# A change to a kernel

A Trainium2 kernel in Tile for eight cores. Each change is traced through the code before it is run; then its result is given, and at the end why.

## The inputs

From the reference program:

~~~python
kernel_name = 'mk_adaln_d1_jaxref_r4_50fd78'
~~~

The reference program's inputs, by name, type and shape, before any split over the cores:

~~~text
L0_attn_x: bfloat16 [8, 1024, 256]
L0_attn_W_q: bfloat16 [256, 256]
L0_attn_W_k: bfloat16 [256, 256]
L0_attn_W_v: bfloat16 [256, 256]
L0_attn_W_o: bfloat16 [256, 256]
L0_attn_W_down_kv: bfloat16 [256, 64]
L0_attn_W_up_k: bfloat16 [64, 256]
L0_attn_W_up_v: bfloat16 [64, 256]
L0_ffn_w_gate: bfloat16 [704, 256]
L0_ffn_w_up: bfloat16 [704, 256]
L0_ffn_w_down: bfloat16 [256, 704]
L0_c: bfloat16 [8, 256]
L0_wmod: bfloat16 [256, 1536]
~~~

## The kernel

This version passes the check below. Lines that stand in the diff are not repeated here, as marked.

~~~python
import numpy as np
from concourse import mybir, bass
F = mybir.dt.float32
B = mybir.dt.bfloat16
R = mybir.dt.float32r
I32 = mybir.dt.int32
AF = mybir.ActivationFunctionType
AX = mybir.AxisListType
OP = mybir.AluOpType
PSUM = bass.MemoryType.PSUM
DRAM = bass.MemoryType.DRAM
S, D, H, HD, DL, INNER = 1024, 256, 16, 16, 64, 704
NT = 8
WIN = 2
NEG = -3.0e38
# ... lines 16 to 24 stand in the diff
    t = np.arange(S)
    Erow = np.exp(0.01 * (t - 511.5)).astype(np.float32)
    d = np.arange(128)
    di, dj = d[:, None], d[None, :]
    Dpp = np.where(di >= dj, 1.0, np.exp(-0.02 * (dj - di))).astype(np.float32)
# ... lines 30 to 38 stand in the diff
        tc.tile_pool(name="pm", bufs=1, space=PSUM) as pm,
# ... lines 40 to 77 stand in the diff
        V.scalar_tensor_tensor(out=sc[:], in0=th[:], scalar=1.0, in1=c[:], op0=OP.add, op1=OP.mult)
        V.tensor_scalar(out=sc[:], in0=sc[:], scalar1=0.5, scalar2=None, op0=OP.mult)
# ... lines 80 to 87 stand in the diff
                T.matmul(pmod[:, j], lhsT=wmod[:, k, j * 128:(j + 1) * 128], rhs=schl[:, k], start=k == 0, stop=k == 1)
# ... lines 89 to 119 stand in the diff
                for i, nme in enumerate(("W_k", "W_v")):
# ... lines 121 to 222 stand in the diff
            V.tensor_scalar(out=scl[:], in0=bm[:], scalar1=float(np.float32(1 / 6)), scalar2=floor, op0=OP.mult, op1=OP.max)
            inv = pool.tile([P, nb], F, name="inv" + tag)
# ... lines 225 to 291 stand in the diff
            pn = ps_misc([16, 128], B)
            T.transpose(pn[:], nm[:], ident[:])
            nmT = wk.tile([16, 128], B, name="nmT")
# ... lines 295 to 365 stand in the diff
                T.transpose(ph[0:w_, i], hq[:, i * 128:i * 128 + w_], ident[:])
            hqT = wk.tile([128, 6, 128], B, name="hqT")
# ... lines 368 to 391 stand in the diff
~~~

## The check

Each version is built for the chip and then run in the instruction-level simulator with its race detector on. The run must end, and the outputs must be finite and agree with the reference within bounds. A version can fail by a data race, a semaphore race, a deadlock, NaN or inf, wrong values, a read of memory that it has not written, or a refusal by the build. The simulator fills memory that was never written with NaN and refuses most reads of bytes that still belong to an earlier tile. Tile gives a tile its slot at its first write; tiles of one tag take their slots in the order in which the code first writes them, while other ready work may be reordered; a deadlock over slots is found when the kernel is built.

## Change 1, to the kernel above

~~~diff
--- before.py
+++ after.py
@@ -16,9 +16,8 @@
 MAGIC = float(1.5 * 2 ** 22)
 def input_shard_spec():
     ax = ("core_a", "core_b", "hbm")
-    return {"L0_attn_x": (ax, None, None), "L0_c": (ax, None)}
-def head(hp):
-    return 2 * (hp % 8) + hp // 8
+    return {"L0_attn_x": (ax, None, None), "L0_c": (ax, None), "L0_ffn_w_gate": (ax, None),
+            "L0_ffn_w_up": (ax, None), "L0_ffn_w_down": (ax, None)}
 def kernel(tc, ins, outs):
     nc = tc.nc
     V, A, G, T, SY = nc.vector, nc.scalar, nc.gpsimd, nc.tensor, nc.sync
@@ -30,9 +29,9 @@
     tabE = nc.inline_tensor(np.stack([1.0 / Erow, Erow]).astype(np.float32).reshape(1, 2, S))
     tabD = nc.inline_tensor(Dpp)
     tabI = nc.inline_tensor(np.eye(128, dtype=np.float32))
+    group = [list(range(8))]
     with (
         tc.tile_pool(name="cst", bufs=1) as cst,
-        tc.tile_pool(name="dr", bufs=1, space=DRAM) as dr,
         tc.tile_pool(name="p1", bufs=2, space=PSUM) as p1,
         tc.tile_pool(name="p2", bufs=2, space=PSUM) as p2,
         tc.tile_pool(name="pav", bufs=1, space=PSUM) as pav,
@@ -40,38 +39,72 @@
     ):
         st_cm = tc.tile_pool(name="st", bufs=1)
         st = st_cm.__enter__()
-        wk = st
         def ps_misc(shape, dt=F):
             return pm.tile(shape, dt, name="misc", tag="misc")
         x = cst.tile([128, NT, D], B, name="x")
-        SY.dma_start(out=x[:], in_=ins["L0_attn_x"][0].rearrange("(t p) d -> p t d", p=128))
+        xin = ins["L0_attn_x"][0].rearrange("(t p) d -> p t d", p=128)
+        SY.dma_start(out=x[:, 0:4], in_=xin[:, 0:4])
+        A.dma_start(out=x[:, 4:8], in_=xin[:, 4:8])
         c = st.tile([128, 2], B, name="c")
-        A.dma_start(out=c[:], in_=ins["L0_c"][0].rearrange("(k p) -> p k", p=128))
+        SY.dma_start(out=c[:], in_=ins["L0_c"][0].rearrange("(k p) -> p k", p=128))
         wmod = st.tile([128, 2, 6 * D], B, name="wmod")
         SY.dma_start(out=wmod[:], in_=ins["L0_wmod"].rearrange("(k p) n -> p k n", p=128))
+        identf = cst.tile([128, 128], F, name="identf")
+        G.dma_start(out=identf[:], in_=tabI[:])
         w4 = {}
-        for i, nme in enumerate(("W_k", "W_v", "W_q", "W_o")):
+        for nme in ("W_k", "W_v", "W_q", "W_o"):
             w = st.tile([128, 2, D], B, name=nme)
-            (A if i < 2 else SY).dma_start(out=w[:], in_=ins["L0_attn_" + nme].rearrange("(k p) n -> p k n", p=128))
+            A.dma_start(out=w[:], in_=ins["L0_attn_" + nme].rearrange("(k p) n -> p k n", p=128))
             w4[nme] = w
         wdn = st.tile([128, 2, DL], B, name="wdn")
-        A.dma_start(out=wdn[:], in_=ins["L0_attn_W_down_kv"].rearrange("(k p) n -> p k n", p=128))
-        wup = st.tile([64, 2, D], B, name="wup")
-        A.dma_start(out=wup[:, 0], in_=ins["L0_attn_W_up_k"][:, :])
-        A.dma_start(out=wup[:, 1], in_=ins["L0_attn_W_up_v"][:, :])
-        identf = cst.tile([128, 128], F, name="identf")
-        G.dma_start(out=identf[:], in_=tabI[:])
-        ident = cst.tile([128, 128], B, name="ident")
-        V.tensor_copy(ident[:], identf[:])
+        SY.dma_start(out=wdn[:], in_=ins["L0_attn_W_down_kv"].rearrange("(k p) n -> p k n", p=128))
+        wup = st.tile([128, 2, D], B, name="wup")
+        for i in range(2):
+            SY.dma_start(out=wup[64 * i:64 * i + 64, 0], in_=ins["L0_attn_W_up_k"][:, :])
+            SY.dma_start(out=wup[64 * i:64 * i + 64, 1], in_=ins["L0_attn_W_up_v"][:, :])
         Dm = cst.tile([128, 128], F, name="Dm")
         G.dma_start(out=Dm[:], in_=tabD[:])
         EE = st.tile([128, 2, S], F, name="EE")
         G.dma_start(out=EE[:], in_=tabE[:].broadcast_to([128, 2, S]))
-        wg = st.tile([88, 2, 8, D], B, name="wg")
-        G.dma_start(out=wg[:, 0], in_=ins["L0_ffn_w_gate"].rearrange("(r p) k -> p r k", p=88))
-        G.dma_start(out=wg[:, 1], in_=ins["L0_ffn_w_up"].rearrange("(r p) k -> p r k", p=88))
-        wd = st.tile([128, 2, INNER], B, name="wd")
-        G.dma_start(out=wd[:], in_=ins["L0_ffn_w_down"].rearrange("(r p) k -> p r k", p=128))
+        wg = st.tile([88, 2, D], B, name="wg")
+        G.dma_start(out=wg[:, 0], in_=ins["L0_ffn_w_gate"][:, :])
+        G.dma_start(out=wg[:, 1], in_=ins["L0_ffn_w_up"][:, :])
+        wd = st.tile([32, INNER], B, name="wd")
+        G.dma_start(out=wd[:], in_=ins["L0_ffn_w_down"][:, :])
+        ident = cst.tile([128, 128], B, name="ident")
+        V.tensor_copy(ident[:], identf[:])
+        halfs = cst.tile([128, NT], F, name="halfs")
+        V.memset(halfs[:], -0.5)
+        QK = [cst.tile([128, 8, S], B, name=f"QK{v}") for v in range(4)]
+        KL, KU, QL, QU = QK
+        KZ = cst.tile([128, 128], B, name="KZ")
+        onesr = st.tile([1, S], B, name="onesr")
+        V.memset(onesr[:], 1.0)
+        V.memset(KZ[:], 0.0)
+        for p in range(2):
+            SY.dma_start(out=KZ[64 * p + 48:64 * p + 49, :], in_=onesr[0:1, 0:128])
+            for v in range(2):
+                SY.dma_start(out=QK[v][64 * p + 48:64 * p + 49], in_=onesr[:].unsqueeze(1).broadcast_to([1, 8, S]))
+        def ln_stats(pool, src, n, tag):
+            sx = pool.tile([128, n, 6], F, name="sx" + tag)
+            mv = pool.tile([128, n, 2], F, name="mv" + tag)
+            for i in range(n):
+                V.bn_stats(out=sx[:, i], in_=src[:, i])
+                V.bn_aggr(out=mv[:, i], in_=sx[:, i])
+            ve = pool.tile([128, n], F, name="ve" + tag)
+            V.tensor_scalar(out=ve[:], in0=mv[:, :, 1], scalar1=1e-5, scalar2=None, op0=OP.add)
+            rs = pool.tile([128, n], F, name="rs" + tag)
+            G.tensor_tensor(out=rs[:], in0=ve[:], in1=halfs[:, 0:n], op=OP.pow)
+            return mv, rs
+        phs = [p2.tile([128, S], F, name="s2", tag="s2") for _ in range(2)]
+        for g in range(2):
+            mv, rs = ln_stats(st, x[:, 4 * g:4 * g + 4], 4, f"a{g}")
+            for i in range(4):
+                tt = 4 * g + i
+                xn = st.tile([128, D], F, name=f"xn{tt % 4}")
+                V.tensor_scalar(out=xn[:], in0=x[:, tt], scalar1=mv[:, i, 0:1], scalar2=rs[:, i:i + 1], op0=OP.subtract, op1=OP.mult)
+                for k in range(2):
+                    T.transpose(phs[k][:, tt * 128:(tt + 1) * 128], xn[:, k * 128:(k + 1) * 128], identf[:])
         th = st.tile([128, 2], F, name="th")
         A.activation(th[:], c[:], AF.Tanh, scale=0.5)
         sc = st.tile([128, 2], F, name="sc")
@@ -80,8 +113,6 @@
         schl = st.tile([128, 2, 2], B, name="schl")
         V.tensor_copy(schl[:, :, 0], sc[:])
         V.tensor_tensor(out=schl[:, :, 1], in0=sc[:], in1=schl[:, :, 0], op=OP.subtract)
-        scb = st.tile([128, 2, 2, 128], B, name="scb")
-        V.tensor_copy(scb[:], schl[:].unsqueeze(3).broadcast_to([128, 2, 2, 128]))
         pmod = ps_misc([128, 4, 2])
         for j in range(4):
             for k in range(2):
@@ -89,31 +120,9 @@
         modT = st.tile([128, 4], F, name="modT")
         V.tensor_reduce(out=modT[:], in_=pmod[:], axis=AX.X, op=OP.add)
         V.tensor_scalar(out=modT[:, 2:4], in0=modT[:, 2:4], scalar1=1.0, scalar2=None, op0=OP.add)
-        modr = cst.tile([128, 4, D], F, name="modr")
-        pmr = p2.tile([128, 4, D], F, name="s2", tag="s2")
-        for n in range(2):
-            for k in range(2):
-                for hl in range(2):
-                    T.matmul(pmr[:, 2 * n:2 * n + 2], lhsT=scb[:, k, hl], rhs=wmod[:, k, 512 + 512 * n:1024 + 512 * n],
-                             start=k == 0 and hl == 0, stop=k == 1 and hl == 1)
-        V.tensor_copy(modr[:], pmr[:])
-        V.tensor_scalar(out=modr[:, 2], in0=modr[:, 2], scalar1=1.0, scalar2=None, op0=OP.add)
-        for g in (0, 3):
-            sg = wk.tile([128, D], F, name="sg")
-            V.tensor_scalar(out=sg[:], in0=modr[:, g], scalar1=0.0, scalar2=2.0, op0=OP.is_ge, op1=OP.mult)
-            ab = wk.tile([128, D], F, name="ab")
-            V.tensor_scalar(out=ab[:], in0=modr[:, g], scalar1=-1.0, scalar2=None, op0=OP.mult)
-            V.tensor_tensor(out=ab[:], in0=ab[:], in1=modr[:, g], op=OP.max)
-            V.tensor_scalar(out=ab[:], in0=ab[:], scalar1=0.25, scalar2=None, op0=OP.max)
-            V.scalar_tensor_tensor(out=modr[:, g], in0=sg[:], scalar=-1.0, in1=ab[:], op0=OP.add, op1=OP.mult)
-        ga, sb_, cb1, gb = (modr[:, i] for i in range(4))
-        wqf = st.tile([128, 2, D], F, name="wqf")
-        V.tensor_copy(wqf[:], w4["W_q"][:])
-        wdnf = st.tile([128, 2, DL], F, name="wdnf")
-        V.tensor_copy(wdnf[:], wdn[:])
-        wupf = st.tile([64, 2, D], F, name="wupf")
-        V.tensor_scalar(out=wupf[:, 0], in0=wup[:, 0], scalar1=0.0625, scalar2=None, op0=OP.mult)
-        V.tensor_copy(wupf[:, 1], wup[:, 1])
+        sahl = st.tile([128, 2, 2], B, name="sahl")
+        V.tensor_copy(sahl[:, :, 0], modT[:, 0:2])
+        V.tensor_tensor(out=sahl[:, :, 1], in0=modT[:, 0:2], in1=sahl[:, :, 0], op=OP.subtract)
         pat = p1.tile([128, 2, D], F, name="s1", tag="s1")
         for mt in range(2):
             for kt in range(2):
@@ -121,102 +130,112 @@
                     T.matmul(pat[:, mt, kt * 128:(kt + 1) * 128], lhsT=w4[nme][:, kt, mt * 128:(mt + 1) * 128], rhs=ident[:],
                              start=i == 0, stop=i == 1)
         AT = st.tile([128, 2, D], F, name="AT")
-        V.tensor_copy(AT[:], pat[:])
-        pb = ps_misc([128, 2, DL])
+        A.copy(AT[:], pat[:])
+        wdnf = st.tile([128, 2, DL], F, name="wdnf")
+        A.copy(wdnf[:], wdn[:])
+        pb = p1.tile([128, 2, DL], F, name="s1", tag="s1")
         for kt in range(2):
             for mt in range(2):
                 T.matmul(pb[:, kt], lhsT=AT[:, mt, kt * 128:(kt + 1) * 128], rhs=wdnf[:, mt], start=mt == 0, stop=mt == 1)
-        Bw = st.tile([128, 2, DL], F, name="Bw")
-        V.tensor_copy(Bw[:], pb[:])
-        wof = cst.tile([128, 2, D], F, name="wof")
-        wo_p = st.tile([128, 2, D], B, name="wo_p")
-        for hp in range(16):
-            h = head(hp)
-            r0 = (hp % 8) * 16
-            G.dma_start(out=wo_p[r0:r0 + 16, hp // 8], in_=ins["L0_attn_W_o"][h * 16:h * 16 + 16, :])
-        V.tensor_tensor(out=wof[:], in0=wo_p[:], in1=ga.unsqueeze(1).broadcast_to([128, 2, D]), op=OP.mult)
-        epsc = cst.tile([128, NT], F, name="epsc")
-        V.memset(epsc[:], -0.5)
-        def ln_stats(src, n, tag):
-            sx = wk.tile([128, n, 6], F, name="sta" + tag)
-            mv = wk.tile([128, n, 2], F, name="mv" + tag)
-            for i in range(n):
-                V.bn_stats(out=sx[:, i], in_=src[:, i])
-                V.bn_aggr(out=mv[:, i], in_=sx[:, i])
-            ve = wk.tile([128, n], F, name="ve" + tag)
-            V.tensor_scalar(out=ve[:], in0=mv[:, :, 1], scalar1=1e-5, scalar2=None, op0=OP.add)
-            rs = wk.tile([128, n], F, name="rs" + tag)
-            G.tensor_tensor(out=rs[:], in0=ve[:], in1=epsc[:, 0:n], op=OP.pow)
-            return mv, rs
-        mv, rs = ln_stats(x, NT, "a")
-        hT = st.tile([128, 2, S], F, name="hT")
-        phs = [p2.tile([128, S], F, name="s2", tag="s2") for _ in range(2)]
-        for tt in range(NT):
-            xn = wk.tile([128, D], F, name="xn")
-            V.tensor_scalar(out=xn[:], in0=x[:, tt], scalar1=mv[:, tt, 0:1], scalar2=rs[:, tt:tt + 1], op0=OP.subtract, op1=OP.mult)
-            for k in range(2):
-                T.transpose(phs[k][:, tt * 128:(tt + 1) * 128], xn[:, k * 128:(k + 1) * 128], identf[:])
+        BB = st.tile([128, 2, 2, 2, DL], B, name="BB")
+        for i in range(2):
+            A.copy(BB[:, 0, :, i], pb[:])
+        for i in range(2):
+            V.tensor_tensor(out=BB[:, 1, :, i], in0=pb[:], in1=BB[:, 0, :, 0], op=OP.subtract)
+        def bb(hl, k):
+            return BB[:, hl, k].rearrange("p a b -> p (a b)")
+        wqp = st.tile([128, 2, 2, 128], B, name="wqp")
+        wupk = st.tile([128, 2, 128], B, name="wupk")
+        for mt in range(2):
+            for k in range(2):
+                V.tensor_copy(wqp[:, k, mt].rearrange("p (pa r pr) -> p pa r pr", pa=2, r=16),
+                              w4["W_q"][:, k, mt * 128:mt * 128 + 128].rearrange("p (pr pa r) -> p pa r pr", pa=2, r=16))
+            V.tensor_scalar(out=wupk[:, mt].rearrange("p (pa r pr) -> p pa r pr", pa=2, r=16),
+                            in0=wup[:, 0, mt * 128:mt * 128 + 128].rearrange("p (pr pa r) -> p pa r pr", pa=2, r=16),
+                            scalar1=0.0625, scalar2=None, op0=OP.mult)
+        pbi = ps_misc([128, 3, 2])
+        for mt in range(2):
+            for k in range(2):
+                T.matmul(pbi[:, mt], lhsT=wqp[:, k, mt], rhs=sahl[:, k], start=k == 0, stop=k == 1)
+        for j in range(2):
+            n = 2 - j
+            for k in range(2):
+                T.matmul(pbi[:, 2, 0:n] if not j else pbi[:, 2, 0:1], lhsT=bb(j, k), rhs=sahl[:, k, 0:n], start=j == 0 and k == 0, stop=j == 1 and k == 1, skip_group_check=True)
+        bia = st.tile([128, 3], F, name="bia")
+        V.tensor_reduce(out=bia[:], in_=pbi[:], axis=AX.X, op=OP.add)
+        hhl = st.tile([128, 2, 2, S], B, name="hhl")
         for k in range(2):
-            A.activation(hT[:, k], phs[k][:], AF.Identity, scale=modT[:, 2 + k:3 + k], bias=modT[:, k:k + 1])
-        latT = st.tile([64, S], F, name="latT")
-        pl = p2.tile([64, S], F, name="s2", tag="s2")
+            A.activation(hhl[:, 0, k], phs[k][:], AF.Copy, scale=modT[:, 2 + k:3 + k])
+            V.scalar_tensor_tensor(out=hhl[:, 1, k], in0=phs[k][:], scalar=modT[:, 2 + k:3 + k], in1=hhl[:, 0, k], op0=OP.mult, op1=OP.subtract)
+        latHL = st.tile([128, S], B, name="latHL")
+        pl = p2.tile([128, S], F, name="s2", tag="s2")
         for n in range(2):
-            for k in range(2):
-                T.matmul(pl[:, n * 512:(n + 1) * 512], lhsT=Bw[:, k], rhs=hT[:, k, n * 512:(n + 1) * 512], start=k == 0, stop=k == 1)
-        A.copy(latT[:], pl[:])
-        scr = [dr.tile([2, 2, 128, S], B, name=f"scr{v}") for v in range(4)]
-        QK = [cst.tile([128, 8, S], B, name=f"QK{v}") for v in range(4)]
-        KL, KU, QL, QU = QK
-        KZ = cst.tile([128, 128], B, name="KZ")
-        onesr = st.tile([1, S], B, name="onesr")
-        V.memset(onesr[:], 1.0)
-        V.memset(KZ[:], 0.0)
-        for v in range(4):
-            G.memset(QK[v][:], 0.0)
-        for p in range(2):
-            SY.dma_start(out=KZ[64 * p + 48:64 * p + 49, :], in_=onesr[0:1, 0:128])
-            for v in range(2):
-                SY.dma_start(out=QK[v][64 * p + 48:64 * p + 49], in_=onesr[:].unsqueeze(1).broadcast_to([1, 8, S]))
-        for isq in range(2):
-            srcs = []
-            for mt in range(2):
+            ns = slice(n * 512, n * 512 + 512)
+            terms = [(bh, hl, k) for hl in range(2) for bh in range(2) for k in range(2) if not (bh and hl)]
+            for i, (bh, hl, k) in enumerate(terms):
+                T.matmul(pl[:, ns], lhsT=bb(bh, k), rhs=hhl[:, hl, k, ns], start=i == 0, stop=i == 5)
+        A.activation(latHL[:], pl[:], AF.Identity, bias=bia[:, 2:3])
+        V.scalar_tensor_tensor(out=latHL[64:128], in0=pl[64:128], scalar=bia[64:128, 2:3], in1=latHL[64:128], op0=OP.add, op1=OP.subtract)
+        seq = 0
+        for mt in range(2):
+            for isq in range(2):
                 pq = p2.tile([128, S], F, name="s2", tag="s2")
                 for n in range(2):
+                    ns = slice(n * 512, n * 512 + 512)
                     if isq:
-                        for k in range(2):
-                            T.matmul(pq[:, n * 512:(n + 1) * 512], lhsT=wqf[:, k, mt * 128:(mt + 1) * 128], rhs=hT[:, k, n * 512:(n + 1) * 512],
-                                     start=k == 0, stop=k == 1)
+                        for i in range(4):
+                            T.matmul(pq[:, ns], lhsT=wqp[:, i % 2, mt], rhs=hhl[:, i // 2, i % 2, ns], start=i == 0, stop=i == 3)
                     else:
-                        T.matmul(pq[:, n * 512:(n + 1) * 512], lhsT=wupf[:, 0, mt * 128:(mt + 1) * 128], rhs=latT[:, n * 512:(n + 1) * 512],
-                                 start=True, stop=True)
-                srcs.append(pq)
-            for lu in range(2):
-                v = 2 * isq + lu
-                e = (lu if isq else 1 - lu)
-                tmp = wk.tile([128, 2, S], F, name="tmp")
-                hi = wk.tile([128, 2, S], B, name="hi")
-                lo = wk.tile([128, 2, S], B, name="lo")
-                for mt in range(2):
-                    V.tensor_tensor(out=tmp[:, mt], in0=srcs[mt][:], in1=EE[:, e], op=OP.mult)
-                    A.copy(hi[:, mt], tmp[:, mt])
-                    (G if mt else V).tensor_tensor(out=lo[:, mt], in0=tmp[:, mt], in1=hi[:, mt], op=OP.subtract)
-                SY.dma_start(out=scr[v][0].rearrange("m p s -> p m s"), in_=hi[:])
-                SY.dma_start(out=scr[v][1].rearrange("m p s -> p m s"), in_=lo[:])
-                order = (0, 0, 1) if isq else (0, 1, 0)
-                for p in range(2):
-                    for g in range(3):
-                        src = scr[v][order[g]].rearrange("m (pr pa r) s -> pa r (m pr) s", pa=2, r=16)[p]
-                        (SY if g % 2 else A).dma_start(out=QK[v][64 * p + 16 * g:64 * p + 16 * g + 16], in_=src)
+                        T.matmul(pq[:, ns], lhsT=wupk[:, mt], rhs=latHL[:, ns], start=True, stop=True)
+                for lu in range(2):
+                    v = 2 * isq + lu
+                    e = lu if isq else 1 - lu
+                    tmp = st.tile([128, S], F, name="tmp", bufs=2)
+                    hi = st.tile([128, S], B, name="hi", bufs=3)
+                    lo = st.tile([128, S], B, name="lo", bufs=3)
+                    if isq:
+                        V.scalar_tensor_tensor(out=tmp[:], in0=pq[:], scalar=bia[:, mt:mt + 1], in1=EE[:, e], op0=OP.add, op1=OP.mult)
+                    else:
+                        V.tensor_tensor(out=tmp[:], in0=pq[:], in1=EE[:, e], op=OP.mult)
+                    A.copy(hi[:], tmp[:])
+                    (G if lu else V).tensor_tensor(out=lo[:], in0=tmp[:], in1=hi[:], op=OP.subtract)
+                    parts = (hi, hi, lo) if isq else (hi, lo, hi)
+                    for pa in range(2):
+                        for g in (0, 2, 1) if not isq else (0, 1, 2):
+                            src = parts[g][64 * pa:64 * pa + 64, :]
+                            seq += 1
+                            (SY, A)[seq % 2].dma_start(out=QK[v][64 * pa + 16 * g:64 * pa + 16 * g + 16, 4 * mt:4 * mt + 4], in_=src)
         Vt = cst.tile([128, NT, H, 33], B, name="Vt")
         G.memset(Vt[:, :, :, 32], 1.0)
         for kb in range(NT):
             pv = p1.tile([128, D], F, name="s1", tag="s1")
-            T.matmul(pv[:], lhsT=latT[:, kb * 128:(kb + 1) * 128], rhs=wupf[:, 1], start=True, stop=True)
+            T.matmul(pv[:], lhsT=latHL[:, kb * 128:(kb + 1) * 128], rhs=wup[:, 1], start=True, stop=True)
             pvh = pv[:].rearrange("p (h e) -> p h e", e=16)
             A.copy(Vt[:, kb, :, 0:16], pvh)
             V.tensor_tensor(out=Vt[:, kb, :, 16:32], in0=pvh, in1=Vt[:, kb, :, 0:16], op=OP.subtract)
-        def fp4(xin, P, nb, out, tag, down, pool, floor=1e-12):
-            N = nb * 16
+        scb = st.tile([128, 2, 2, 128], B, name="scb")
+        V.tensor_copy(scb[:], schl[:].unsqueeze(3).broadcast_to([128, 2, 2, 128]))
+        modr = cst.tile([128, 4, D], F, name="modr")
+        for n in range(2):
+            pmr = p1.tile([128, 2, D], F, name="s1", tag="s1")
+            for k in range(2):
+                for hl in range(2):
+                    T.matmul(pmr[:], lhsT=scb[:, k, hl], rhs=wmod[:, k, 512 + 512 * n:1024 + 512 * n],
+                             start=k == 0 and hl == 0, stop=k == 1 and hl == 1)
+            A.copy(modr[:, 2 * n:2 * n + 2], pmr[:])
+        V.tensor_scalar(out=modr[:, 2], in0=modr[:, 2], scalar1=1.0, scalar2=None, op0=OP.add)
+        for g in (0, 3):
+            sg = st.tile([128, D], F, name="sg")
+            V.tensor_scalar(out=sg[:], in0=modr[:, g], scalar1=0.0, scalar2=2.0, op0=OP.is_ge, op1=OP.mult)
+            ab = st.tile([128, D], F, name="ab")
+            V.tensor_scalar(out=ab[:], in0=modr[:, g], scalar1=-1.0, scalar2=None, op0=OP.mult)
+            V.tensor_tensor(out=ab[:], in0=ab[:], in1=modr[:, g], op=OP.max)
+            V.tensor_scalar(out=ab[:], in0=ab[:], scalar1=0.25, scalar2=None, op0=OP.max)
+            V.scalar_tensor_tensor(out=modr[:, g], in0=sg[:], scalar=-1.0, in1=ab[:], op0=OP.add, op1=OP.mult)
+        ga, sb_, cb1, gb = (modr[:, i] for i in range(4))
+        wof = cst.tile([128, 2, D], F, name="wof")
+        G.tensor_tensor(out=wof[:], in0=w4["W_o"][:], in1=ga.unsqueeze(1).broadcast_to([128, 2, D]), op=OP.mult)
+        def fp4(xin, P, nb, out, tag, pool, E1, down=False, floor=1e-12):
             bm = pool.tile([P, nb], F, name="bm" + tag)
             V.tensor_reduce(out=bm[:], in_=xin, axis=AX.X, op=OP.max, apply_absolute_value=True)
             scl = pool.tile([P, nb], F, name="scl" + tag)
@@ -225,67 +244,83 @@
             V.reciprocal(out=inv[:], in_=scl[:])
             if down:
                 V.tensor_scalar(out=inv[:], in0=inv[:], scalar1=float(1 - 2.0 ** -21), scalar2=None, op0=OP.mult)
-            xn_ = pool.tile([P, nb, 16], F, name="xq" + tag)
-            V.tensor_tensor(out=xn_[:], in0=xin, in1=inv[:].unsqueeze(2).broadcast_to([P, nb, 16]), op=OP.mult)
+            xs = pool.tile([P, nb, 16], F, name="xs" + tag)
+            E1.tensor_tensor(out=xs[:], in0=xin, in1=inv[:].unsqueeze(2).broadcast_to([P, nb, 16]), op=OP.mult)
             mg = pool.tile([P, nb, 16], F, name="mg" + tag)
-            V.tensor_scalar(out=mg[:].bitcast(I32), in0=xn_[:].bitcast(I32), scalar1=0x7F800000, scalar2=None, op0=OP.bitwise_and)
+            V.tensor_scalar(out=mg[:].bitcast(I32), in0=xs[:].bitcast(I32), scalar1=0x7F800000, scalar2=None, op0=OP.bitwise_and)
             V.tensor_scalar(out=mg[:], in0=mg[:], scalar1=1.0, scalar2=MAGIC, op0=OP.max, op1=OP.mult)
-            V.tensor_tensor(out=xn_[:], in0=xn_[:], in1=mg[:], op=OP.add)
-            V.tensor_tensor(out=xn_[:], in0=xn_[:], in1=mg[:], op=OP.subtract)
-            V.tensor_tensor(out=out, in0=xn_[:], in1=scl[:].unsqueeze(2).broadcast_to([P, nb, 16]), op=OP.mult)
-        gu = cst.tile([128, 2, 2, INNER], R, name="gu")
+            E1.tensor_tensor(out=xs[:], in0=xs[:], in1=mg[:], op=OP.add)
+            E1.tensor_tensor(out=xs[:], in0=xs[:], in1=mg[:], op=OP.subtract)
+            E1.tensor_tensor(out=out, in0=xs[:], in1=scl[:].unsqueeze(2).broadcast_to([P, nb, 16]), op=OP.mult)
+        def blk(ap):
+            return ap.rearrange("p (b e) -> p b e", e=16)
+        guS = st.tile([128, 2, 2, 88], R, name="guS")
         for m in range(2):
-            for r in range(8):
-                wq_ = wk.tile([88, D], F, name="wq_")
-                fp4(wg[:, m, r].rearrange("p (b e) -> p b e", e=16), 88, 16, wq_[:].rearrange("p (b e) -> p b e", e=16), "w", True, wk)
-                pw = ps_misc([128, 2, 88])
-                for k in range(2):
-                    T.transpose(pw[:, k], wq_[:, k * 128:(k + 1) * 128], identf[0:88, 0:88])
-                A.copy(gu[:, m, :, r * 88:(r + 1) * 88], pw[:])
+            wq_ = st.tile([88, D], F, name="wq_")
+            fp4(blk(wg[:, m]), 88, 16, blk(wq_[:]), "w", st, G, True)
+            pw = ps_misc([128, 2, 88])
+            for k in range(2):
+                T.transpose(pw[:, k], wq_[:, k * 128:(k + 1) * 128], identf[0:88, 0:88])
+            A.copy(guS[:, m], pw[:])
+        wdS = st.tile([128, 6, 32], B, name="wdS")
+        wq_ = st.tile([32, INNER], F, name="wdq")
+        fp4(blk(wd[:]), 32, 44, blk(wq_[:]), "d", st, G, True)
+        pw = ps_misc([128, 6, 32])
+        for i in range(6):
+            w_ = min(128, INNER - i * 128)
+            T.transpose(pw[0:w_, i], wq_[:, i * 128:i * 128 + w_], identf[0:32, 0:32])
+        V.memset(wdS[64:128, 5], 0.0)
+        V.tensor_copy(wdS[:, 0:5], pw[:, 0:5])
+        V.tensor_copy(wdS[0:64, 5], pw[0:64, 5])
+        gu = cst.tile([128, 8, 2, 2, 88], R, name="gu")
+        wdR = st.tile([128, 8, 6, 32], B, name="wdR")
+        with tc.collective(replica_groups=group, shared_outs=[gu[:], wdR[:]], sems=2) as cc:
+            cc.remote_dma_broadcast_einops(gu[:].rearrange("p r m k n -> p r (m k n)"), guS[:].rearrange("p m k n -> p (m k n)"),
+                                           remote_sem=cc.sems[0], repeat="R p f -> S p R f")
+            cc.remote_dma_broadcast_einops(wdR[:].rearrange("p r i n -> p r (i n)"), wdS[:].rearrange("p i n -> p (i n)"),
+                                           remote_sem=cc.sems[1], repeat="R p f -> S p R f")
+            cc.wait_inc(cc.sems[0], 16, acquire=[gu[:]])
+            cc.wait_inc(cc.sems[1], 16, acquire=[wdR[:]])
         wdT = cst.tile([128, 6, D], B, name="wdT")
-        for r in range(2):
-            wq_ = wk.tile([128, INNER], F, name="wdq")
-            fp4(wd[:, r].rearrange("p (b e) -> p b e", e=16), 128, 44, wq_[:].rearrange("p (b e) -> p b e", e=16), "d", True, wk)
-            for i in range(6):
-                w_ = min(128, INNER - i * 128)
-                pw = ps_misc([128, 128])
-                T.transpose(pw[0:w_], wq_[:, i * 128:i * 128 + w_], identf[:])
-                V.scalar_tensor_tensor(out=wdT[0:w_, i, r * 128:(r + 1) * 128], in0=pw[0:w_], scalar=0.5, in1=gb[0:w_, r * 128:(r + 1) * 128], op0=OP.mult, op1=OP.mult)
-        outl = cst.tile([128, NT, D], B, name="outl")
+        for r in range(8):
+            rc = slice(32 * r, 32 * r + 32)
+            V.scalar_tensor_tensor(out=wdT[:, :, rc], in0=wdR[:, r], scalar=0.5, in1=gb[:, rc].unsqueeze(1).broadcast_to([128, 6, 32]), op0=OP.mult, op1=OP.mult)
         st_cm.__exit__(None, None, None)
         wk_cm = tc.tile_pool(name="wk", bufs=2, reuse_waits="tile")
         wk = wk_cm.__enter__()
-        pt_cm = tc.tile_pool(name="pt", bufs=4, reuse_waits="tile")
-        ptp = pt_cm.__enter__()
-        def pass1(qt):
-            sd = wk.tile([128, H, 128], F, name="sd")
-            md = wk.tile([128, H], F, name="md")
-            mo = wk.tile([128, H], F, name="mo")
+        p1st = {}
+        def pass1_diag(qt, g):
+            if g == 0:
+                p1st[qt] = (wk.tile([128, 8, 2, 128], F, name="sd"), wk.tile([128, H], F, name="md"), wk.tile([128, H], F, name="mo"))
+            sd, md, mo = p1st[qt]
             qs = slice(qt * 128, qt * 128 + 128)
-            for p in range(2):
-                r = slice(64 * p, 64 * p + 64)
-                for g in range(2):
-                    pd = p1.tile([128, 4, 128], F, name="s1", tag="s1")
-                    for j in range(4):
-                        T.matmul(pd[:, j], lhsT=QL[r, 4 * g + j, qs], rhs=KL[r, 4 * g + j, qs], start=True, stop=True)
-                    hs = slice(8 * p + 4 * g, 8 * p + 4 * g + 4)
-                    V.tensor_tensor(out=sd[:, hs], in0=pd[:], in1=Dm[:].unsqueeze(1).broadcast_to([128, 4, 128]), op=OP.mult)
-                    V.tensor_reduce(out=md[:, hs], in_=sd[:, hs], axis=AX.X, op=OP.max)
+            pds = [p1.tile([128, 4, 128], F, name="s1", tag="s1") for _ in range(2)]
+            for j in range(4):
+                for p in range(2):
+                    r = slice(64 * p, 64 * p + 48)
+                    T.matmul(pds[p][:, j], lhsT=QL[r, 4 * g + j, qs], rhs=KL[r, 4 * g + j, qs], start=True, stop=True)
+            for p in range(2):
+                V.tensor_tensor(out=sd[:, 4 * g:4 * g + 4, p], in0=pds[p][:], in1=Dm[:].unsqueeze(1).broadcast_to([128, 4, 128]), op=OP.mult)
+            V.tensor_reduce(out=md[:, 8 * g:8 * g + 8], in_=sd[:, 4 * g:4 * g + 4], axis=AX.X, op=OP.max)
+        def pass1_off(qt, pr):
+            sd, md, mo = p1st[qt]
+            qs = slice(qt * 128, qt * 128 + 128)
             lo_b, hi_b = max(0, qt - WIN), min(NT - 1, qt + WIN)
-            for pr in range(8):
-                for p in range(2):
-                    r = slice(64 * p, 64 * p + 64)
-                    po = p1.tile([128, 512], F, name="s1", tag="s1")
-                    n = 0
-                    if qt > lo_b:
-                        w_ = (qt - lo_b) * 128
-                        T.matmul(po[:, 0:w_], lhsT=QL[r, pr, qs], rhs=KL[r, pr, lo_b * 128:qt * 128], start=True, stop=True)
-                        n = w_
-                    if hi_b > qt:
-                        w_ = (hi_b - qt) * 128
-                        T.matmul(po[:, n:n + w_], lhsT=QU[r, pr, qs], rhs=KU[r, pr, (qt + 1) * 128:(hi_b + 1) * 128], start=True, stop=True)
-                        n += w_
-                    V.tensor_reduce(out=mo[:, 8 * p + pr:8 * p + pr + 1], in_=po[:, 0:n], axis=AX.X, op=OP.max)
+            pos = [p1.tile([128, 512], F, name="s1", tag="s1") for _ in range(2)]
+            wl, wh = (qt - lo_b) * 128, (hi_b - qt) * 128
+            for p in range(2):
+                r = slice(64 * p, 64 * p + 48)
+                if wl:
+                    T.matmul(pos[p][:, 0:wl], lhsT=QL[r, pr, qs], rhs=KL[r, pr, lo_b * 128:qt * 128], start=True, stop=True)
+            for p in range(2):
+                r = slice(64 * p, 64 * p + 48)
+                if wh:
+                    T.matmul(pos[p][:, wl:wl + wh], lhsT=QU[r, pr, qs], rhs=KU[r, pr, (qt + 1) * 128:(hi_b + 1) * 128], start=True, stop=True)
+            for p in range(2):
+                V.tensor_reduce(out=mo[:, 2 * pr + p:2 * pr + p + 1], in_=pos[p][:, 0:wl + wh], axis=AX.X, op=OP.max)
+        def pass1_end(qt):
+            sd, md, mo = p1st[qt]
+            qs = slice(qt * 128, qt * 128 + 128)
             nm = wk.tile([128, H], B, name="nm")
             V.tensor_tensor(out=mo[:], in0=mo[:], in1=md[:], op=OP.max)
             V.tensor_scalar(out=nm[:], in0=mo[:], scalar1=-1.0, scalar2=None, op0=OP.mult)
@@ -295,71 +330,90 @@
             V.tensor_copy(nmT[:], pn[:])
             for p in range(2):
                 for i, q in enumerate((QL, QU)):
-                    (SY if i else G).dma_start(out=q[64 * p + 48:64 * p + 49, :, qs], in_=nmT[8 * p:8 * p + 8, :])
-            return sd
-        def pass2(qt, sd):
+                    SY.dma_start(out=q[64 * p + 48:64 * p + 49, :, qs], in_=nmT[:].rearrange("(a b) q -> b a q", b=2)[p])
+        p2st = {}
+        def pass2_scores(qt, pr):
+            sd = p1st[qt][0]
             qs = slice(qt * 128, qt * 128 + 128)
-            o = wk.tile([128, H, 16], F, name="o")
-            for p in range(2):
-                r = slice(64 * p, 64 * p + 64)
-                av = pav.tile([128, 8, 33], F, name="av")
-                for pr in range(8):
-                    hp = 8 * p + pr
-                    s2 = p2.tile([128, NT, 128], F, name="s2", tag="s2")
-                    T.matmul(s2[:, qt], lhsT=sd[:, hp], rhs=identf[:], is_transpose=True, start=True, stop=False, skip_group_check=True)
-                    T.matmul(s2[:, qt], lhsT=KZ[r], rhs=QL[r, pr, qs], start=False, stop=True, skip_group_check=True)
-                    for kb in range(NT):
-                        if kb == qt:
-                            continue
-                        kk, qq = (KL, QL) if kb < qt else (KU, QU)
-                        T.matmul(s2[:, kb], lhsT=kk[r, pr, kb * 128:(kb + 1) * 128], rhs=qq[r, pr, qs], start=True, stop=True, skip_group_check=True)
-                    pT = ptp.tile([128, NT, 128], B, name="pT")
-                    A.activation(pT[:], s2[:], AF.Exp)
-                    for kb in range(NT):
-                        T.matmul(av[:, pr], lhsT=pT[:, kb], rhs=Vt[:, kb, head(hp)], start=kb == 0, stop=kb == NT - 1)
+            ss = [p2.tile([128, NT, 128], F, name="s2", tag="s2") for _ in range(2)]
+            for p in range(2):
+                T.matmul(ss[p][:, qt], lhsT=sd[:, pr, p], rhs=identf[:], is_transpose=True, start=True, stop=False, skip_group_check=True)
+            for p in range(2):
+                r = slice(64 * p, 64 * p + 49)
+                T.matmul(ss[p][:, qt], lhsT=KZ[r], rhs=QL[r, pr, qs], start=False, stop=True, skip_group_check=True)
+            for kb in range(NT):
+                if kb == qt:
+                    continue
+                kk, qq = (KL, QL) if kb < qt else (KU, QU)
+                for p in range(2):
+                    r = slice(64 * p, 64 * p + 49)
+                    T.matmul(ss[p][:, kb], lhsT=kk[r, pr, kb * 128:(kb + 1) * 128], rhs=qq[r, pr, qs], start=True, stop=True, skip_group_check=True)
+            pts = []
+            for p in range(2):
+                pT = wk.tile([128, NT, 128], B, name="pT", bufs=4)
+                A.activation(pT[:], ss[p][:], AF.Exp)
+                pts.append(pT)
+            return pts
+        def pass2_av(qt, pr, pts):
+            if pr == 0:
+                p2st[qt] = wk.tile([128, H, 16], F, name="o")
+            o = p2st[qt]
+            if pr % 4 == 0:
+                p2st["av"] = pav.tile([128, 8, 33], F, name="av")
+            av = p2st["av"]
+            for p in range(2):
+                j = 2 * (pr % 4) + p
+                for kb in range(NT):
+                    T.matmul(av[:, j], lhsT=pts[p][:, kb], rhs=Vt[:, kb, 2 * pr + p], start=kb == 0, stop=kb == NT - 1)
+            if pr % 4 == 3:
                 rin = wk.tile([128, 8], F, name="rin")
                 V.reciprocal(out=rin[:], in_=av[:, :, 32])
                 oo = wk.tile([128, 8, 16], F, name="oo")
                 V.tensor_reduce(out=oo[:], in_=av[:, :, 0:32].rearrange("p h (two e) -> p h e two", two=2), axis=AX.X, op=OP.add)
-                V.tensor_tensor(out=o[:, 8 * p:8 * p + 8], in0=oo[:], in1=rin[:].unsqueeze(2).broadcast_to([128, 8, 16]), op=OP.mult)
-            return o
-        def tail(qt, o):
+                V.tensor_tensor(out=o[:, 2 * pr - 6:2 * pr + 2], in0=oo[:], in1=rin[:].unsqueeze(2).broadcast_to([128, 8, 16]), op=OP.mult)
+        def tail(qt):
+            of = p2st[qt][:].rearrange("p h e -> p (h e)")
             po = ps_misc([128, 2, 128])
-            of = o[:].rearrange("p h e -> p (h e)")
             for k in range(2):
                 T.transpose(po[:, k], of[:, k * 128:(k + 1) * 128], identf[:])
             oT = wk.tile([128, 2, 128], F, name="oT")
             A.copy(oT[:], po[:])
             px = ps_misc([128, D])
-            for k in range(2):
-                T.matmul(px[:], lhsT=oT[:, k], rhs=wof[:, k], start=k == 0, stop=k == 1)
+            T.matmul(px[:], lhsT=ident[:], rhs=x[:, qt], start=True, stop=False)
+            for k in range(2):
+                T.matmul(px[:], lhsT=oT[:, k], rhs=wof[:, k], start=False, stop=k == 1)
             x1 = wk.tile([128, 1, D], F, name="x1")
-            V.tensor_tensor(out=x1[:, 0], in0=px[:], in1=x[:, qt], op=OP.add)
-            mv2, rs2 = ln_stats(x1, 1, "b")
+            A.copy(x1[:, 0], px[:])
+            yield
+            mv2, rs2 = ln_stats(wk, x1, 1, "b")
             h2 = wk.tile([128, D], F, name="h2")
             V.tensor_scalar(out=h2[:], in0=x1[:, 0], scalar1=mv2[:, 0, 0:1], scalar2=rs2[:, 0:1], op0=OP.subtract, op1=OP.mult)
-            V.tensor_tensor(out=h2[:], in0=h2[:], in1=cb1, op=OP.mult)
-            V.tensor_tensor(out=h2[:], in0=h2[:], in1=sb_, op=OP.add)
+            G.tensor_tensor(out=h2[:], in0=h2[:], in1=cb1, op=OP.mult)
+            G.tensor_tensor(out=h2[:], in0=h2[:], in1=sb_, op=OP.add)
+            yield
             xq = wk.tile([128, D], F, name="xq")
-            fp4(h2[:].rearrange("p (b e) -> p b e", e=16), 128, 16, xq[:].rearrange("p (b e) -> p b e", e=16), "h", False, wk)
+            fp4(blk(h2[:]), 128, 16, blk(xq[:]), "h", wk, G)
+            yield
             pq = ps_misc([128, 2, 128])
             for k in range(2):
                 T.transpose(pq[:, k], xq[:, k * 128:(k + 1) * 128], identf[:])
             xT = wk.tile([128, 2, 128], R, name="xT")
             A.copy(xT[:], pq[:])
             hh = wk.tile([128, INNER], F, name="hh")
-            for c0 in range(0, INNER, 256):
-                w_ = min(256, INNER - c0)
-                pg = ps_misc([128, 2, 256])
-                for m in range(2):
-                    for k in range(2):
-                        T.matmul(pg[:, m, 0:w_], lhsT=xT[:, k], rhs=gu[:, m, k, c0:c0 + w_], start=k == 0, stop=k == 1)
-                tg = wk.tile([128, 256], F, name="tg")
-                A.activation(tg[:, 0:w_], pg[:, 0, 0:w_], AF.Tanh, scale=0.5)
-                V.scalar_tensor_tensor(out=tg[:, 0:w_], in0=tg[:, 0:w_], scalar=1.0, in1=pg[:, 0, 0:w_], op0=OP.add, op1=OP.mult)
-                V.tensor_tensor(out=hh[:, c0:c0 + w_], in0=tg[:, 0:w_], in1=pg[:, 1, 0:w_], op=OP.mult)
+            for ch in range(4):
+                pg = ps_misc([128, 2, 2, 88])
+                for k in range(2):
+                    T.matmul(pg[:].rearrange("p m r n -> p r m n"), lhsT=xT[:, k], rhs=gu[:, 2 * ch:2 * ch + 2, :, k], start=k == 0, stop=k == 1)
+                gate, up = pg[:, 0].rearrange("p r n -> p (r n)"), pg[:, 1].rearrange("p r n -> p (r n)")
+                tg = wk.tile([128, 176], F, name="tg")
+                A.activation(tg[:], gate, AF.Tanh, scale=0.5)
+                V.scalar_tensor_tensor(out=tg[:], in0=tg[:], scalar=1.0, in1=gate, op0=OP.add, op1=OP.mult)
+                V.tensor_tensor(out=hh[:, ch * 176:ch * 176 + 176], in0=tg[:], in1=up, op=OP.mult)
+                if ch % 2:
+                    yield
             hq = wk.tile([128, INNER], B, name="hq")
-            fp4(hh[:].rearrange("p (b e) -> p b e", e=16), 128, 44, hq[:].rearrange("p (b e) -> p b e", e=16), "i", False, wk, 2e-12)
+            fp4(blk(hh[:]), 128, 44, blk(hq[:]), "i", wk, G, False, 2e-12)
+            yield
             ph = ps_misc([128, 6, 128], B)
             for i in range(6):
                 w_ = min(128, INNER - i * 128)
@@ -368,24 +422,43 @@
             A.copy(hqT[:, 0:5], ph[:, 0:5])
             A.copy(hqT[0:64, 5], ph[0:64, 5])
             pf = ps_misc([128, D])
+            T.matmul(pf[:], lhsT=identf[:], rhs=x1[:, 0], start=True, stop=False)
             for i in range(6):
                 w_ = min(128, INNER - i * 128)
-                T.matmul(pf[:], lhsT=hqT[0:w_, i], rhs=wdT[0:w_, i], start=i == 0, stop=i == 5)
-            V.tensor_tensor(out=outl[:, qt], in0=pf[:], in1=x1[:, 0], op=OP.add)
-        sd = pass1(0)
-        for qt in range(NT):
-            nxt = pass1(qt + 1) if qt + 1 < NT else None
-            o = pass2(qt, sd)
-            tail(qt, o)
-            sd = nxt
-        pt_cm.__exit__(None, None, None)
+                T.matmul(pf[:], lhsT=hqT[0:w_, i], rhs=wdT[0:w_, i], start=False, stop=i == 5)
+            ot = wk.tile([128, D], B, name="ot")
+            A.copy(ot[:], pf[:])
+            every = wk.tile([128, 8, D], B, name="every")
+            with tc.collective(replica_groups=group, shared_outs=[every[:]], sems=1) as cc:
+                cc.remote_dma_broadcast_einops(every[:], ot[:], remote_sem=cc.sems[0], repeat="R p f -> S p R f")
+                cc.wait_inc(cc.sems[0], 16, acquire=[every[:]])
+            SY.dma_start(out=outs[0].rearrange("r (t p) d -> t p r d", p=128)[qt], in_=every[:])
+            yield
+        for g in range(2):
+            pass1_diag(0, g)
+        for pr in range(8):
+            pass1_off(0, pr)
+        pass1_end(0)
+        tl = None
+        for qt in range(NT + 1):
+            if qt < NT:
+                if qt + 1 < NT:
+                    pass1_diag(qt + 1, 0)
+                    pass1_diag(qt + 1, 1)
+                prev = None
+                for pr in range(8):
+                    pts = pass2_scores(qt, pr)
+                    if prev:
+                        pass2_av(qt, *prev)
+                    prev = (pr, pts)
+                    if qt + 1 < NT:
+                        pass1_off(qt + 1, pr)
+                    if tl:
+                        next(tl, None)
+                pass2_av(qt, *prev)
+                if qt + 1 < NT:
+                    pass1_end(qt + 1)
+            for _ in tl or ():
+                pass
+            tl = tail(qt) if qt < NT else None
         wk_cm.__exit__(None, None, None)
-        mine = dr.tile([S, D], B, name="mine")
-        every = dr.tile([8, S, D], B, name="every")
-        SY.dma_start(out=mine[:].rearrange("(t p) d -> p t d", p=128), in_=outl[:])
-        with tc.collective(replica_groups=[list(range(8))], shared_outs=[every[:]], sems=1) as cc:
-            (recv,) = cc.sems
-            inc = cc.remote_dma_broadcast_einops(every[:], mine[:], remote_sem=recv, repeat="R s d -> S R s d")
-            cc.wait_inc(recv, inc if isinstance(inc, int) else 16, acquire=[every[:]])
-        for r in range(8):
-            (SY if r % 2 else A).dma_start(out=outs[0][r], in_=every[r])
~~~

### Trace

1. The hunks in order.
 - Header: three FFN weights become sharded over the eight cores (gate and up 88 rows each, down 32 rows); `head` goes.
 - Pools: the DRAM pool goes.
 - Loads: x in two halves; `wup` is now 128 partitions, loaded twice; the `G.memset` of the four QK tiles goes.
 - LayerNorm moves up; h becomes a bf16 hi/lo pair `hhl`; `BB`, `wqp`, `wupk`, `bia`, `latHL` are new.
 - QK is filled by SBUF-to-SBUF DMAs instead of through DRAM.
 - fp4 takes an engine; the quantized weights are shared by a collective into `gu` and `wdR`.
 - pass1 and pass2 are split and interleaved, heads now paired as 2*pr+p; `tail` becomes a generator with one collective per tile.

2. Does any read meet QK rows no longer zeroed? Rows 64p+16g..+16 for g=0,1,2 come from DMAs, pa=0,1 and mt=0,1, so 0-47 and 64-111 are full. Row 48 and row 112 of KL and KU get `onesr`. QL and QU get those rows for tile qt from `nmT` in `pass1_end(qt)`. pass1 reads `slice(64 * p, 64 * p + 48)`, pass2 reads `+ 49` after pass1_end of that tile. Rows 49-63 are never read, and KZ is memset whole. Closed by the two slice lengths.

3. Does the new DMA put heads in the right place? wqp column order is (pa r pr) taken from (pr pa r) with pr=4. Partition 64pa+4r+pr of `hi` therefore holds head 2(4mt+pr)+pa, dimension r. The destination `[16, 4, S]` walks r then pr, so element order agrees. Its shape differs from `[64, S]`, but the element counts are equal; the old nmT DMA had the same kind of difference, [1,8,128] from [8,128]. Partitions are in dim 0 on both sides. Parts are hi,lo,hi for K and hi,hi,lo for Q, giving hi·hi+lo·hi+hi·lo. Closed.

4. Are the bias and lat terms complete? `terms` has six entries: (bh,hl) = (0,0),(1,0),(0,1) with two k each; start at 0, stop at 5. The shift left out of hhl enters as `bia`: pbi[:,0:2] from wqp, pbi[:,2] from bb(0) on both sahl parts plus bb(1) on the hi part. The start for index 2 clears the bank's bits but not the data, as the Trainium skill says of PSUM, and groups 0 and 1 are finished. BB repeats the 64 columns twice, so pl rows 64-127 copy rows 0-63; `latHL[64:128]` becomes the residual, and the doubled wup rows add both. All operands of that in-place line start at partition 64. V has one PSUM operand in each of these lines.

5. Is PSUM enough, and do slots turn? s1 takes 2 banks, s2 two slots of 4 KiB = 4, av 1, misc 1: 8 banks. phs holds both s2 slots until hhl is made; pl is next and waits only for phs reads already in code order. misc: each tile in `tail` is consumed before the next yield, and pass1_end comes after the eighth `next`, so no tile spans another.

6. Do different row tiles write one bank? p=0 and p=1 use `pds[p]`, `pos[p]`, `ss[p]`, separate tiles and so separate banks. In ss[p] bank qt//4, the transpose (start) then KZ (no start) follow, with only the other tile between them, so bits stay. The kb matmuls start only after. In `av`, each j finishes its eight kb before the next start. Closed.

7. Do rotating tiles survive? pT has bufs=4: scores(pr) takes two, the previous pair is still held, and av(prev) is issued before scores(pr+1). sd has two slots: sd(qt) and sd(qt+1) at trip qt, and sd(qt-1) is done. `o` of qt is read by tail(qt) in the first step of trip qt+1; the new o takes the other slot. The tail has seven yields against eight `next` calls; for the last tile, trip 8 drains it. No cycle.

8. Head order: md[8g+2j+p], mo[2pr+p], Vt[2pr+p], o[2pr-6:2pr+2] at pr=3 is 0:8 and at pr=7 is 8:16, with natural W_o rows. nmT split `(a b)` at b=p gives heads 2a+p, a DMA with a step of two partitions in dim 0. The md reduction has output [128,8] against an input [128,4,2,128]: 8 results either way. Whether the builder demands equal ranks is not printed; the byte count fits.

9. Weights: guS is p m k n, gu is p r m k n, the matmul takes 2·2·88 = 352 columns, and pg is 1408 bytes in one bank. Hidden index is 88r+n, chunks of 176. wdS block 5 rows 64-127 are zeroed, so `wdT` reads nothing unwritten. `wd` shard r gives columns 32r..32r+32. The R order is the one the old output gather used.

10. The collectives: is the destination ready, and does 16 count all senders? Every core runs the same order, and send precedes `wait_inc` with acquire on every read tile. Old code waited for `inc if isinstance(inc, int) else 16`; whether inc was an integer other than 16 is not shown. `every` rotates over two slots; the reader is the SY DMA before reuse, and the ready handshake belongs to the collective builder, which is not printed. The Trainium skill says a float32r destination in a DMA counts as a cast, legal only from GpSimd; gu and guS are both R, and the engine issuing the remote DMA is not printed. No crossbar transpose runs, so that remote-write hazard is absent.

11. Legality on engines: G lines use SBUF only (fp4 xs, h2, wof, lo). `AF.Copy` with a per-partition scale and no bias pointer has the form scale*in; the ScalarE page allows a pointer scale. Matmul pairs match: ident with x in bf16, identf with x1 in fp32, xT with gu in R.

12. Space: cst about 98 KiB, st about 83 KiB, wk about 77 KiB after st is gone. The larger sum, about 181 KiB, is below the roughly 208 KiB usable.

13. Numerics: h carries a hi/lo pair, about 16 bits; wdR is rounded to bf16 before the gate multiply, an error near 2^-9, small beside the bf16 output. No division by new zeros; the fp4 floors stay.

14. Weighing: nothing traced fails for certain. The unshown risks are the fixed increment of 16, the R-typed remote DMA and the md rank, which would appear as a hang or semaphore race or as a refusal. The riskiest new access is the read of the unzeroed QK tiles, closed by the 48 and 49 row slices. The forecast is a pass.

Verdict before the run: it passes the check (chance of passing: 70 in 100).

### Result

The version passed the check.

## Why change 1 passed

A near version read memory that it had not written, or went out of bounds:

~~~text
concourse.bass_interp.WorkerFailure: Worker process crashed during simulation: 1 (exit code 1), 3 (exit code 1), 5 (exit code 1), 7 (exit code 1), 8 (exit code 1)
Worker 1 raised RuntimeError: Attempt to read data for sbuf tensor QK2_154 (id: 24) accessed memory that's partially uninitialized
(The other workers' errors are in this exception's `raised`, and on stderr.)
~~~

From that version to this one:

~~~diff
--- before.py
+++ after.py
@@ -298,5 +298,5 @@
             for j in range(4):
                 for p in range(2):
-                    r = slice(64 * p, 64 * p + 49)
+                    r = slice(64 * p, 64 * p + 48)
                     T.matmul(pds[p][:, j], lhsT=QL[r, 4 * g + j, qs], rhs=KL[r, 4 * g + j, qs], start=True, stop=True)
             for p in range(2):
@@ -310,9 +310,9 @@
             wl, wh = (qt - lo_b) * 128, (hi_b - qt) * 128
             for p in range(2):
-                r = slice(64 * p, 64 * p + 49)
+                r = slice(64 * p, 64 * p + 48)
                 if wl:
                     T.matmul(pos[p][:, 0:wl], lhsT=QL[r, pr, qs], rhs=KL[r, pr, lo_b * 128:qt * 128], start=True, stop=True)
             for p in range(2):
-                r = slice(64 * p, 64 * p + 49)
+                r = slice(64 * p, 64 * p + 48)
                 if wh:
                     T.matmul(pos[p][:, wl:wl + wh], lhsT=QU[r, pr, qs], rhs=KU[r, pr, (qt + 1) * 128:(hi_b + 1) * 128], start=True, stop=True)
~~~

The risky edit is the removal of `G.memset(QK[v][:], 0.0)`. In the old kernel it wrote every row, so 64-row reads were safe. Afterwards each half p has written rows only where a DMA lands: 48 rows from `hi` and `lo`, plus row `64 * p + 48`.

That row differs by tile. For KL and KU it comes from `onesr` at setup. For QL and QU it comes only from `nmT` in `pass1_end(qt)`, for one `qs` at a time, and `nmT` is computed from the maxima that pass1 finds. So pass1 must not read it: `r = slice(64 * p, 64 * p + 48)` stops one row short. pass2 reads `64 * p + 49`, after `pass1_end` of that tile, and the rows above are read by nobody.

The near version had 49 rows in all three pass1 slices, one in `pass1_diag` and two in `pass1_off`. Its message names `QK2_154`, which is QL (`KL, KU, QL, QU = QK`), "partially uninitialized": 48 rows written, one not. The message names no instruction; the likely first reader is the `QL[r, 4 * g + j, qs]` matmul of `pass1_diag(0, 0)`. The deciding rule, that never-written memory may as a rule not be read, is the check's and the message's.

On a chip. No chip run of this version is shown, and a pass in the simulator leaves that open.

The trace in hindsight. The forecast was right. Step 2 decided it: it listed the rows that DMAs write, placed row 48 of QL and QU in `pass1_end(qt)`, and closed on the 48 and 49 row slices, which is exactly what the near run shows. 

The open doubts of steps 8 and 10 are settled for the build and simulator: the rank of the `md` reduction and the R-typed broadcast were accepted. The count 16 is right: in a `repeat=` push each of the eight senders adds 2 to every receiver's semaphore, and this core's later reads and writes of the acquired buffers wait for that count. Step 10 rested there on collective code that is not printed.

To carry over. When a change drops a whole-tile memset, list the rows that remaining writers fill and when, and check each reader's partition slice against them, especially a row whose value is computed from that reader's own result.
